# Warm-up matmuls, split first weight load, earlier first score tile, and a reordered schedule for the tail and last tile of a raw Bass cross-attention kernel

A Trainium2 kernel in raw Bass, reviewed for correctness before it was run.

## The reference

~~~python
import numpy as np
import jax
import jax.numpy as jnp
def _softmax(x, axis=-1):
    return jax.nn.softmax(x, axis=axis)
def _gelu(x):
    return jax.nn.gelu(x, approximate=True)
def _silu(x):
    return jax.nn.silu(x)
def _sigmoid(x):
    return jax.nn.sigmoid(x)
def _layernorm(x, axis=-1, eps=1e-05):
    m = jnp.mean(x, axis=axis, keepdims=True)
    v = jnp.var(x, axis=axis, keepdims=True)
    return (x - m) / jnp.sqrt(v + eps)
def _scatter_add(tgt, idx, src, axis=0):
    return tgt.at[idx].add(src)
def _segment_sum(src, seg, n):
    return jax.ops.segment_sum(src, seg, n)
kernel_name = 'mk_xattn_seq_d1_seqx_r2_5eebc4'
def setup_inputs(seed: int=0):
    np.random.seed(seed)
    _w = jnp.asarray
    def _rec_inputs():
        import jax
        import jax.numpy as jnp
        _rk = jax.random.key(seed)
        x = -0.0009896 + 1 * jax.random.normal(jax.random.fold_in(_rk, 1), (2, 2048, 512), jnp.float32)
        _lenS = 2048 - jax.random.randint(jax.random.fold_in(_rk, 7), (2,), 0, max(1, 2048 // 4) + 1, jnp.int32)
        _lenS2 = 77 - jax.random.randint(jax.random.fold_in(_rk, 8), (2,), 0, max(1, 77 // 4) + 1, jnp.int32)
        _ctx_768P = jax.random.normal(jax.random.fold_in(_rk, 11), (2, 16, 384), jnp.float32)
        _ctx_768c = jax.random.dirichlet(jax.random.fold_in(_rk, 511), 0.3 * jnp.ones((16,), jnp.float32), (2, 77))
        _ctx_768t = jnp.einsum('bsk,bkd->bsd', _ctx_768c, _ctx_768P)
        _ctx_768t = _ctx_768t * jax.lax.rsqrt(jnp.mean(jnp.square(_ctx_768t)) + 1e-12) * 0.953939
        ctx_768 = 0.00095986 + 0.999812 * (_ctx_768t + 0.3 * jax.random.normal(jax.random.fold_in(_rk, 611), (2, 77, 384), jnp.float32))
        _validS = jnp.arange(2048)[None, :] < _lenS[:, None]
        _validS2 = jnp.arange(77)[None, :] < _lenS2[:, None]
        _causal = jnp.tril(jnp.ones((2048, 2048), dtype=bool))
        mask_BxS2_if1 = jnp.where(jnp.ones((2, 77), dtype=bool), 1, 0).astype(jnp.int32)
        return (x, ctx_768, mask_BxS2_if1)
    x, ctx_768, mask_BxS2_if1 = _rec_inputs()
    def _L0_xattn_setup():
        import jax, jax.numpy as jnp
        import numpy as np
        import math
        H = 8
        D = 512
        D_I = 512
        D_L = 384
        EPS = 1e-05
        key = jax.random.key(seed)
        ks = jax.random.split(key, 8)
        B, NQ, NK = (8, 196, 128)
        img_embed = jax.random.normal(ks[0], (B, NQ, D_I), dtype=jnp.float32)
        sent_embed = jax.random.normal(ks[1], (B, NK, D_L), dtype=jnp.float32)
        atten_mask = jnp.ones((B, NK), dtype=jnp.int32)
        Wq = jax.random.normal(ks[2], (D_I, H * D), dtype=jnp.float32) * (1.0 / math.sqrt(D_I))
        Wk = jax.random.normal(ks[3], (D_L, H * D), dtype=jnp.float32) * (1.0 / math.sqrt(D_L))
        Wv = jax.random.normal(ks[4], (D_L, H * D), dtype=jnp.float32) * (1.0 / math.sqrt(D_L))
        Wo = jax.random.normal(ks[5], (H * D, D_I), dtype=jnp.float32) * (1.0 / math.sqrt(H * D))
        gamma = jnp.ones((D_I,), dtype=jnp.float32)
        beta = jnp.zeros((D_I,), dtype=jnp.float32)
        return {'img_embed': img_embed, 'sent_embed': sent_embed, 'atten_mask': atten_mask, 'Wq': Wq, 'Wk': Wk, 'Wv': Wv, 'Wo': Wo, 'gamma': gamma, 'beta': beta}
    _L0_xattn_all = _L0_xattn_setup()
    _L0_xattn_in = {k: v for k, v in _L0_xattn_all.items() if k in ('Wq', 'Wk', 'Wv', 'Wo', 'gamma', 'beta')}
    del _L0_xattn_all
    return {'x': x, 'ctx_768': ctx_768, 'mask_BxS2_if1': mask_BxS2_if1, 'L0_xattn_Wq': _L0_xattn_in['Wq'], 'L0_xattn_Wk': _L0_xattn_in['Wk'], 'L0_xattn_Wv': _L0_xattn_in['Wv'], 'L0_xattn_Wo': _L0_xattn_in['Wo'], 'L0_xattn_gamma': _L0_xattn_in['gamma'], 'L0_xattn_beta': _L0_xattn_in['beta']}
def reference(x, ctx_768, mask_BxS2_if1, L0_xattn_Wq, L0_xattn_Wk, L0_xattn_Wv, L0_xattn_Wo, L0_xattn_gamma, L0_xattn_beta):
    import jax
    import jax.numpy as jnp
    def _L0_xattn_ref(img_embed, sent_embed, atten_mask, Wq, Wk, Wv, Wo, gamma, beta):
        import jax, jax.numpy as jnp
        import numpy as np
        import math
        H = 8
        D = 512
        D_I = 512
        D_L = 384
        EPS = 1e-05
        B = img_embed.shape[0]
        Q = (img_embed @ Wq).reshape(B, -1, H, D).transpose(0, 2, 1, 3)
        K = (sent_embed @ Wk).reshape(B, -1, H, D).transpose(0, 2, 1, 3)
        V = (sent_embed @ Wv).reshape(B, -1, H, D).transpose(0, 2, 1, 3)
        score = jnp.einsum('bhqd,bhkd->bhqk', Q, K) / math.sqrt(D)
        mask = (atten_mask != 0)[:, None, None, :]
        score = jnp.where(mask, score, -jnp.inf)
        attn = jax.nn.softmax(score, axis=-1)
        ctx = jnp.einsum('bhqk,bhkd->bqhd', attn, V).reshape(B, -1, H * D)
        out = ctx @ Wo + img_embed
        mu = jnp.mean(out, axis=-1, keepdims=True)
        var = jnp.var(out, axis=-1, keepdims=True)
        return (out - mu) * jax.lax.rsqrt(var + EPS) * gamma + beta
    x = _L0_xattn_ref(x, ctx_768, mask_BxS2_if1, L0_xattn_Wq, L0_xattn_Wk, L0_xattn_Wv, L0_xattn_Wo, L0_xattn_gamma, L0_xattn_beta)
    return x
_drawn_inputs = setup_inputs
def setup_inputs(seed=0):
    import zlib
    import numpy as np
    out = dict(_drawn_inputs(seed))
    spreads = {'L0_xattn_gamma': (1.0, 0.2), 'L0_xattn_beta': (0.0, 0.1)}
    factors = {}
    for name, (base, spread) in spreads.items():
        noise = np.random.default_rng([zlib.crc32(name.encode()), seed]).standard_normal(out[name].shape)
        drawn = base * np.exp(spread * noise) if base else spread * noise
        out[name] = jnp.asarray(drawn.astype(out[name].dtype))
    for name, factor in factors.items():
        out[name] = (out[name] * factor).astype(out[name].dtype)
    return out
~~~

## The kernel before

This version passed the check below.

~~~python
from contextlib import ExitStack
import concourse.bass as bass
from concourse import mybir
F32 = mybir.dt.float32
F32R = mybir.dt.float32r
I32 = mybir.dt.int32
ALU = mybir.AluOpType
ACT = mybir.ActivationFunctionType
AX_X = mybir.AxisListType.X
P = 128
EPS = 1e-5
DMA_INC = 16
HALF_LOWEST = -3.0e38
class Shapes:
    def __init__(self, x_tiles, ctx_t, w_proj, w_out, mask):
        self.tiles = x_tiles.shape[0]
        self.model_t = x_tiles.shape[2]
        self.model = self.model_t * P
        self.ctx_t = ctx_t.shape[1]
        self.toks = ctx_t.shape[2]
        self.batches, self.keys = mask.shape
        self.heads = w_proj.shape[0]
        self.dim = w_proj.shape[3]
        self.dim_t = self.dim // P
        self.row = self.heads * self.keys
        self.half = self.row // 2
        self.key_t = -(-self.row // P)
        self.per_batch = self.tiles // self.batches
        assert self.toks == self.batches * self.keys and self.half <= 512 and self.heads % 2 == 0
        assert 2 * self.toks <= 512 and self.model <= 512 and self.dim_t % 2 == 0 and self.model_t % 2 == 0
        assert self.batches == 2
    def key_rows(self, j):
        return min(P, self.row - j * P)
def transposes_after(s):
    plan, j = [], 0
    for h in range(s.heads + 1):
        ready = []
        while j < s.key_t and j * P + s.key_rows(j) <= s.keys * h:
            ready += [(j, b) for b in range(s.batches)]
            j += 1
        plan.append(ready)
    return plan
def build(nc, x_tiles, x_rows, ctx_t, wk, wq_t, wv, wo, mask, gamma, beta, out):
    s = Shapes(x_tiles, ctx_t, wk, wo, mask)
    T, H, USES = s.tiles, s.heads, 2 * s.heads
    W_RING, X_RING, XS_RING, OUT_RING = 3, 3, 3, 3
    CHUNK = 2
    CHUNKS = T // CHUNK
    plan = transposes_after(s)
    groups = [g for part in plan for g in part]
    group_no = {g: n for n, g in enumerate(groups)}
    with ExitStack() as stack:
        def sb(name, shape, dt=F32):
            return stack.enter_context(nc.sbuf_tensor(name, shape, dt))
        def sem(name):
            return stack.enter_context(nc.semaphore(name))
        ctx_sb = sb("ctx_sb", [P, s.ctx_t, s.toks])
        identity = sb("identity", [P, P])
        gamma_sb = sb("gamma_sb", [P, s.model])
        beta_sb = sb("beta_sb", [P, s.model])
        mask_sb = sb("mask_sb", [P, s.toks], I32)
        mask_low = sb("mask_low", [P, s.toks])
        mask_bias = sb("mask_bias", [P, s.batches, s.row])
        minus_half = sb("minus_half", [P, 1])
        w_proj_sb = [sb(f"w_proj{n}", [P, s.ctx_t, s.dim]) for n in range(W_RING)]
        w_out_sb = [sb(f"w_out{n}", [P, s.dim_t, s.model]) for n in range(W_RING)]
        kv_t = [sb(f"kv_t{n}", [P, s.dim_t, s.toks]) for n in range(2)]
        a_hi = sb("a_hi", [P, s.model_t, s.batches, s.row], F32R)
        a_lo = sb("a_lo", [P, s.model_t, s.batches, s.row], F32R)
        vw_hi = sb("vw_hi", [P, s.batches, s.key_t, s.model], F32R)
        vw_lo = sb("vw_lo", [P, s.batches, s.key_t, s.model], F32R)
        xt_in = [sb(f"xt_in{n}", [P, CHUNK, s.model]) for n in range(X_RING)]
        x_in = [sb(f"x_in{n}", [P, CHUNK, s.model]) for n in range(X_RING)]
        xt_hi = [sb(f"xt_hi{n}", [P, s.model_t, P], F32R) for n in range(XS_RING)]
        xt_lo = [sb(f"xt_lo{n}", [P, s.model_t, P], F32R) for n in range(XS_RING)]
        masked = sb("masked", [P, s.row])
        prob = [sb(f"prob{n}", [P, s.row]) for n in range(2)]
        neg_max = [sb(f"neg_max{n}", [P, H]) for n in range(2)]
        sums = [sb(f"sums{n}", [P, H]) for n in range(2)]
        inv_sums = sb("inv_sums", [P, H])
        stats = sb("stats", [P, 6])
        mean_var = [sb(f"mean_var{n}", [P, 2]) for n in range(2)]
        var_eps = sb("var_eps", [P, 1])
        rstd = sb("rstd", [P, 1])
        with nc.sbuf_tensor("vw_t", [P, s.model_t, s.batches, s.row], F32) as vw_t:
            pass
        pt_hi = [sb(f"pt_hi{n}", [P, s.key_t, P], F32R) for n in range(2)]
        pt_lo = [sb(f"pt_lo{n}", [P, s.key_t, P], F32R) for n in range(2)]
        resid = sb("resid", [P, s.model])
        centred = [sb(f"centred{n}", [P, s.model]) for n in range(2)]
        out_sb = [sb(f"out_sb{n}", [P, s.model]) for n in range(OUT_RING)]
        pairs = [stack.enter_context(nc.psum_tensor(f"pair{n}", [P, 2, 512], F32)) for n in range(4)]
        ps_scores = pairs[0:2]
        ps_pt = pairs[2]
        ps_out = pairs[3]
        ps_proj = pairs[0]
        ps_outp = pairs[2]
        ps_vw = pairs[3]
        ld_ctx, ld_small = sem("ld_ctx"), sem("ld_small")
        ld_w_proj = [sem(f"ld_w_proj{n}") for n in range(W_RING)]
        ld_w_out = [sem(f"ld_w_out{n}") for n in range(W_RING)]
        ld_xt = [sem(f"ld_xt{n}") for n in range(X_RING)]
        ld_x = [sem(f"ld_x{n}") for n in range(X_RING)]
        stored = [sem(f"stored{n}") for n in range(OUT_RING)]
        pe_proj, pe_outp, pe_vw = sem("pe_proj"), sem("pe_outp"), sem("pe_vw")
        pe_scores, pe_pt, pe_out = sem("pe_scores"), sem("pe_pt"), sem("pe_out")
        act_kv, act_a_hi, act_vw_hi = sem("act_kv"), sem("act_a_hi"), sem("act_vw_hi")
        act_xt_hi, act_exp, act_pt_hi = sem("act_xt_hi"), sem("act_exp"), sem("act_pt_hi")
        dve_mask = sem("dve_mask")
        dve_a_lo, dve_vw_t, dve_vw_lo = sem("dve_a_lo"), sem("dve_vw_t"), sem("dve_vw_lo")
        dve_masked, dve_max, dve_inv, dve_prob = sem("dve_masked"), sem("dve_max"), sem("dve_inv"), sem("dve_prob")
        dve_pt_lo, dve_resid, dve_stats, dve_mv = sem("dve_pt_lo"), sem("dve_resid"), sem("dve_stats"), sem("dve_mv")
        dve_centred = sem("dve_centred")
        pool_const, pool_xt_lo = sem("pool_const"), sem("pool_xt_lo")
        pool_ve, pool_rstd, pool_scaled, pool_out = sem("pool_ve"), sem("pool_rstd"), sem("pool_scaled"), sem("pool_out")
        def use(n, ring):
            return DMA_INC * (n // ring + 1)
        def slab(psum_pair, bank):
            return psum_pair[:, bank, 0:2 * s.toks]
        def by_batch(ap):
            return ap.rearrange("p (m b k) -> p m b k", m=2, b=s.batches)
        def head_cols(t, bank, h):
            return t[:, 2 * bank:2 * bank + 2, :, h * s.keys:(h + 1) * s.keys]
        block = stack.enter_context(nc.Block())
        @block.sync
        def _(sp):
            xt_v = x_tiles.rearrange("t p k q -> p t (k q)")
            x_v = x_rows.rearrange("(t p) n -> p t n", p=P)
            def load_xt(c):
                if c >= X_RING:
                    sp.wait_ge(act_xt_hi, CHUNK * (c - X_RING + 1))
                    sp.wait_ge(pool_xt_lo, CHUNK * (c - X_RING + 1))
                sp.dma_start(xt_in[c % X_RING][:, :, :], xt_v[:, CHUNK * c:CHUNK * (c + 1), :])\
                  .then_inc(ld_xt[c % X_RING], DMA_INC)
            def load_x(c):
                if c >= X_RING:
                    sp.wait_ge(dve_resid, CHUNK * (c - X_RING + 1))
                sp.dma_start(x_in[c % X_RING][:, :, :], x_v[:, CHUNK * c:CHUNK * (c + 1), :])\
                  .then_inc(ld_x[c % X_RING], DMA_INC)
            sp.dma_start(ctx_sb[:, :, :], ctx_t).then_inc(ld_ctx, DMA_INC)
            for u in range(USES):
                h = u % H
                proj, outw = (wk, wq_t) if u < H else (wv, wo)
                if u >= W_RING:
                    sp.wait_ge(pe_proj, 2 * (u - W_RING + 1))
                sp.dma_start(w_proj_sb[u % W_RING][:, :, :], proj[h]).then_inc(ld_w_proj[u % W_RING], DMA_INC)
                if u >= W_RING:
                    sp.wait_ge(pe_outp, 2 * (u - W_RING + 1))
                sp.dma_start(w_out_sb[u % W_RING][:, :, :], outw[h]).then_inc(ld_w_out[u % W_RING], DMA_INC)
                if H // 2 <= u < H // 2 + X_RING:
                    load_xt(u - H // 2)
                    load_x(u - H // 2)
            for i in range(T + OUT_RING):
                if i % CHUNK == 0 and X_RING + i // CHUNK < CHUNKS:
                    load_xt(X_RING + i // CHUNK)
                if i % CHUNK == 0 and i >= 2 * CHUNK and X_RING <= i // CHUNK + 1 < CHUNKS:
                    load_x(i // CHUNK + 1)
                t = i - OUT_RING
                if t >= 0:
                    sp.wait_ge(pool_out, t + 1)
                    sp.dma_start(out[t * P:(t + 1) * P, :], out_sb[t % OUT_RING][:, :])\
                      .then_inc(stored[t % OUT_RING], DMA_INC)
            for n in range(OUT_RING):
                sp.wait_ge(stored[n], DMA_INC * len(range(n, T, OUT_RING)))
        @block.tensor
        def _(pe):
            def project(u):
                pe.wait_ge(ld_w_proj[u % W_RING], use(u, W_RING))
                w = w_proj_sb[u % W_RING]
                for m in range(s.dim_t):
                    bank, at = m // 2, (m % 2) * s.toks
                    if m % 2 == 0 and u > 0:
                        pe.wait_ge(act_kv, 2 * (u - 1) + bank + 1)
                    for k in range(s.ctx_t):
                        mm = pe.matmul(ps_proj[:, bank, at:at + s.toks], w[:, k, m * P:(m + 1) * P],
                                       ctx_sb[:, k, :], start=(k == 0), stop=(k == s.ctx_t - 1))
                    if m % 2:
                        mm.then_inc(pe_proj, 1)
            def out_product(u):
                pe.wait_ge(ld_w_out[u % W_RING], use(u, W_RING))
                pe.wait_ge(act_kv, 2 * (u + 1))
                w = w_out_sb[u % W_RING]
                for m in range(s.model_t):
                    bank, at = m // 2, (m % 2) * s.toks
                    if m % 2 == 0 and u > 0:
                        if u <= H:
                            pe.wait_ge(dve_a_lo, 2 * (u - 1) + bank + 1)
                        else:
                            pe.wait_ge(dve_vw_t, 2 * (u - 1 - H) + bank + 1)
                    for k in range(s.dim_t):
                        mm = pe.matmul(ps_outp[:, bank, at:at + s.toks], w[:, k, m * P:(m + 1) * P],
                                       kv_t[u % 2][:, k, :], start=(k == 0), stop=(k == s.dim_t - 1))
                    if m % 2:
                        mm.then_inc(pe_outp, 1)
            def transpose_vw(h):
                for j, b in plan[h]:
                    n, rows = group_no[j, b], s.key_rows(j)
                    pe.wait_ge(dve_vw_t, 2 * h)
                    if n >= 2:
                        pe.wait_ge(dve_vw_lo, n - 1)
                    for m in range(s.model_t):
                        mm = pe.transpose(ps_vw[0:rows, b, m * P:(m + 1) * P],
                                          vw_t[:, m, b, j * P:j * P + rows], identity[:, :])
                    mm.then_inc(pe_vw, 1)
            def scores(i):
                b = i // s.per_batch
                pe.wait_ge(act_xt_hi, i + 1)
                pe.wait_ge(pool_xt_lo, i + 1)
                if i >= 2:
                    pe.wait_ge(dve_masked, i - 1)
                hi, lo = xt_hi[i % XS_RING], xt_lo[i % XS_RING]
                passes = [(hi, a_hi), (hi, a_lo), (lo, a_hi)]
                for k in range(s.model_t):
                    for n, (xs, a) in enumerate(passes):
                        for half in range(2):
                            mm = pe.matmul(ps_scores[i % 2][:, half, 0:s.half], xs[:, k, :],
                                           a[:, k, b, half * s.half:(half + 1) * s.half],
                                           start=(k == 0 and n == 0),
                                           stop=(k == s.model_t - 1 and n == len(passes) - 1))
                mm.then_inc(pe_scores, 1)
            def transpose_prob(i):
                pe.wait_ge(dve_prob, i + 1)
                if i >= 1:
                    pe.wait_ge(dve_pt_lo, 2 * i)
                for j in range(s.key_t):
                    rows = s.key_rows(j)
                    mm = pe.transpose(ps_pt[0:rows, j // 4, (j % 4) * P:(j % 4 + 1) * P],
                                      prob[i % 2][:, j * P:j * P + rows], identity[:, :])
                mm.then_inc(pe_pt, 1)
            def out_rows(i):
                b = i // s.per_batch
                pe.wait_ge(dve_pt_lo, 2 * (i + 1))
                if i >= 2:
                    pe.wait_ge(dve_resid, i - 1)
                hi, lo = pt_hi[i % 2], pt_lo[i % 2]
                passes = [(hi, vw_hi), (hi, vw_lo), (lo, vw_hi)]
                for j in range(s.key_t):
                    rows = s.key_rows(j)
                    for n, (ps, v) in enumerate(passes):
                        mm = pe.matmul(ps_out[:, i % 2, 0:s.model], ps[0:rows, j, :], v[0:rows, b, j, :],
                                       start=(j == 0 and n == 0),
                                       stop=(j == s.key_t - 1 and n == len(passes) - 1))
                mm.then_inc(pe_out, 1)
            pe.wait_ge(ld_ctx, DMA_INC)
            project(0)
            for u in range(USES):
                if u + 1 < USES:
                    project(u + 1)
                out_product(u)
                if u == H:
                    pe.wait_ge(pool_const, 2)
                if u >= H:
                    transpose_vw(u - H)
            pe.wait_ge(dve_a_lo, 2 * H)
            scores(0)
            transpose_vw(H)
            for i in range(1, T + 2):
                if i < T:
                    scores(i)
                if i - 1 < T:
                    if i == 1:
                        pe.wait_ge(dve_vw_t, 2 * H)
                    transpose_prob(i - 1)
                if i >= 2:
                    if i == 2:
                        pe.wait_ge(dve_vw_lo, len(groups))
                    out_rows(i - 2)
        @block.scalar
        def _(act):
            act.dma_start(mask_sb[:, :], mask.rearrange("b k -> (b k)").partition_broadcast(P)).then_inc(ld_small, DMA_INC)
            act.dma_start(gamma_sb[:, :], gamma.partition_broadcast(P)).then_inc(ld_small, DMA_INC)
            act.dma_start(beta_sb[:, :], beta.partition_broadcast(P)).then_inc(ld_small, DMA_INC)
            def copy_kv(u):
                scale = float(s.dim) ** -0.5 if u < H else 1.0
                if u >= 2:
                    act.wait_ge(pe_outp, 2 * (u - 1))
                for bank in range(2):
                    act.wait_ge(pe_proj, 2 * u + bank + 1)
                    act.activation(kv_t[u % 2][:, 2 * bank:2 * bank + 2, :],
                                   slab(ps_proj, bank).rearrange("p (m k) -> p m k", m=2),
                                   ACT.Copy, scale=scale).then_inc(act_kv, 1)
            def split_a(u):
                for bank in range(2):
                    act.wait_ge(pe_outp, 2 * u + bank + 1)
                    act.activation(head_cols(a_hi, bank, u), by_batch(slab(ps_outp, bank)), ACT.Copy)\
                       .then_inc(act_a_hi, 1)
            def split_vw(h):
                for j, b in plan[h]:
                    rows = s.key_rows(j)
                    act.wait_ge(pe_vw, group_no[j, b] + 1)
                    act.activation(vw_hi[0:rows, b, j, :], ps_vw[0:rows, b, 0:s.model], ACT.Copy)\
                       .then_inc(act_vw_hi, 1)
            def split_xt(i):
                c = i // CHUNK
                act.wait_ge(ld_xt[c % X_RING], use(c, X_RING))
                if i >= XS_RING:
                    act.wait_ge(pe_scores, i - XS_RING + 1)
                act.activation(xt_hi[i % XS_RING][:, :, :],
                               xt_in[c % X_RING][:, i % CHUNK, :].rearrange("p (k q) -> p k q", q=P),
                               ACT.Copy).then_inc(act_xt_hi, 1)
            def exps(i):
                act.wait_ge(dve_max, i + 1)
                for h in range(H):
                    cols = slice(h * s.keys, (h + 1) * s.keys)
                    e = act.activation(prob[i % 2][:, cols], masked[:, cols], ACT.Exp,
                                       bias=neg_max[i % 2][:, h:h + 1], accum_out=sums[i % 2][:, h:h + 1])
                e.then_inc(act_exp, 1)
            def split_pt(i):
                act.wait_ge(pe_pt, i + 1)
                if i >= 2:
                    act.wait_ge(pe_out, i - 1)
                full = s.row // P
                act.activation(pt_hi[i % 2][:, 0:full, :],
                               ps_pt[:, 0, :].rearrange("p (j q) -> p j q", q=P), ACT.Copy).then_inc(act_pt_hi, 1)
                act.activation(pt_hi[i % 2][0:s.row % P, full, :], ps_pt[0:s.row % P, 1, 0:P],
                               ACT.Copy).then_inc(act_pt_hi, 1)
            copy_kv(0)
            for u in range(USES):
                if u + 1 < USES:
                    copy_kv(u + 1)
                if u < H:
                    split_a(u)
                else:
                    split_vw(u - H)
                if u == H:
                    split_xt(0)
                    split_xt(1)
            exps(0)
            split_xt(2)
            split_vw(H)
            for i in range(1, T + 1):
                split_pt(i - 1)
                if i < T:
                    exps(i)
                if i + 2 < T:
                    split_xt(i + 2)
        @block.vector
        def _(dve):
            dve.wait_ge(ld_small, 3 * DMA_INC)
            dve.tensor_scalar(mask_low[:, :], mask_sb[:, :], 0.0, HALF_LOWEST, ALU.is_equal, ALU.mult)\
               .then_inc(dve_mask, 1)
            dve.wait_ge(dve_mask, 1)
            low = mask_low[:, :].rearrange("p (b k) -> p b k", b=s.batches).unsqueeze(2)\
                .to_broadcast([P, s.batches, H, s.keys])
            dve.tensor_tensor(mask_bias[:, :, :].rearrange("p b (h k) -> p b h k", h=H), low, low, ALU.add)\
               .then_inc(dve_mask, 1)
            def split_a(u):
                for bank in range(2):
                    dve.wait_ge(act_a_hi, 2 * u + bank + 1)
                    dve.tensor_tensor(head_cols(a_lo, bank, u), by_batch(slab(ps_outp, bank)),
                                      head_cols(a_hi, bank, u).bitcast(F32), ALU.subtract).then_inc(dve_a_lo, 1)
            def copy_vw_t(h):
                for bank in range(2):
                    dve.wait_ge(pe_outp, 2 * (H + h) + bank + 1)
                    dve.tensor_copy(head_cols(vw_t, bank, h), by_batch(slab(ps_outp, bank))).then_inc(dve_vw_t, 1)
            def split_vw(h):
                for j, b in plan[h]:
                    rows = s.key_rows(j)
                    dve.wait_ge(act_vw_hi, group_no[j, b] + 1)
                    dve.tensor_tensor(vw_lo[0:rows, b, j, :], ps_vw[0:rows, b, 0:s.model],
                                      vw_hi[0:rows, b, j, :].bitcast(F32), ALU.subtract).then_inc(dve_vw_lo, 1)
            def mask_and_max(i):
                b = i // s.per_batch
                dve.wait_ge(pe_scores, i + 1)
                if i >= 1:
                    dve.wait_ge(act_exp, i)
                dve.tensor_tensor(masked[:, :].rearrange("p (a k) -> p a k", a=2), ps_scores[i % 2][:, :, 0:s.half],
                                  mask_bias[:, b, :].rearrange("p (a k) -> p a k", a=2), ALU.add)\
                   .then_inc(dve_masked, 1)
                dve.wait_ge(dve_masked, i + 1)
                dve.tensor_reduce(neg_max[i % 2][:, :], masked[:, :].rearrange("p (h k) -> p h k", h=H), AX_X,
                                  ALU.max, negate=True).then_inc(dve_max, 1)
            def normalise(i):
                dve.wait_ge(act_exp, i + 1)
                dve.reciprocal(inv_sums[:, :], sums[i % 2][:, :]).then_inc(dve_inv, 1)
                dve.wait_ge(dve_inv, i + 1)
                by_head = prob[i % 2][:, :].rearrange("p (h k) -> p h k", h=H)
                dve.tensor_tensor(by_head, by_head, inv_sums[:, :].unsqueeze(2).to_broadcast([P, H, s.keys]),
                                  ALU.mult).then_inc(dve_prob, 1)
            def split_pt(i):
                full = s.row // P
                dve.wait_ge(act_pt_hi, 2 * i + 1)
                dve.tensor_tensor(pt_lo[i % 2][:, 0:full, :], ps_pt[:, 0, :].rearrange("p (j q) -> p j q", q=P),
                                  pt_hi[i % 2][:, 0:full, :].bitcast(F32), ALU.subtract).then_inc(dve_pt_lo, 1)
                dve.wait_ge(act_pt_hi, 2 * i + 2)
                dve.tensor_tensor(pt_lo[i % 2][0:s.row % P, full, :], ps_pt[0:s.row % P, 1, 0:P],
                                  pt_hi[i % 2][0:s.row % P, full, :].bitcast(F32), ALU.subtract)\
                   .then_inc(dve_pt_lo, 1)
            def residual(i):
                c = i // CHUNK
                dve.wait_ge(pe_out, i + 1)
                dve.wait_ge(ld_x[c % X_RING], use(c, X_RING))
                dve.wait_ge(dve_centred, i)
                y = resid[:, :]
                dve.tensor_tensor(y, ps_out[:, i % 2, 0:s.model], x_in[c % X_RING][:, i % CHUNK, :], ALU.add)\
                   .then_inc(dve_resid, 1)
                dve.wait_ge(dve_resid, i + 1)
                dve.bn_stats(stats[:, :], y).then_inc(dve_stats, 1)
                dve.wait_ge(dve_stats, i + 1)
                if i >= 2:
                    dve.wait_ge(pool_out, i - 1)
                mv = mean_var[i % 2]
                dve.bn_aggr(mv[:, :], stats[:, :]).then_inc(dve_mv, 1)
                dve.wait_ge(dve_mv, i + 1)
                dve.scalar_tensor_tensor(out=centred[i % 2][:, :], in0=y, scalar=mv[:, 0:1], in1=gamma_sb[:, :],
                                         op0=ALU.subtract, op1=ALU.mult).then_inc(dve_centred, 1)
            for u in range(USES):
                if u < H:
                    split_a(u)
                else:
                    copy_vw_t(u - H)
                    split_vw(u - H)
            mask_and_max(0)
            normalise(0)
            split_vw(H)
            for i in range(1, T + 2):
                if i < T:
                    mask_and_max(i)
                if i - 1 < T:
                    split_pt(i - 1)
                if i < T:
                    normalise(i)
                if i >= 2:
                    residual(i - 2)
        @block.gpsimd
        def _(pool):
            pool.memset(minus_half[:, :], -0.5)
            pool.memset(identity[:, :], 0.0).then_inc(pool_const, 1)
            pool.wait_ge(pool_const, 1)
            pool.affine_select(out=identity[:, :], in_=identity[:, :], compare_op=ALU.not_equal, fill=1.0, base=0,
                               pattern=[[-1, P]], channel_multiplier=1).then_inc(pool_const, 1)
            pool.wait_ge(pool_const, 2)
            def split_xt(i):
                c = i // CHUNK
                pool.wait_ge(act_xt_hi, i + 1)
                src = xt_in[c % X_RING][:, i % CHUNK, :].rearrange("p (k q) -> p k q", q=P)
                pool.tensor_tensor(xt_lo[i % XS_RING][:, :, :], src, xt_hi[i % XS_RING][:, :, :].bitcast(F32),
                                   ALU.subtract).then_inc(pool_xt_lo, 1)
            def scale_and_shift(i):
                c, o = centred[i % 2][:, :], out_sb[i % OUT_RING][:, :]
                pool.wait_ge(dve_mv, i + 1)
                pool.tensor_scalar(var_eps[:, :], mean_var[i % 2][:, 1:2], EPS, None, ALU.add).then_inc(pool_ve, 1)
                pool.wait_ge(pool_ve, i + 1)
                pool.tensor_tensor(rstd[:, :], var_eps[:, :], minus_half[:, :], ALU.pow).then_inc(pool_rstd, 1)
                pool.wait_ge(pool_rstd, i + 1)
                pool.wait_ge(dve_centred, i + 1)
                pool.tensor_scalar(c, c, rstd[:, 0:1], 1.0, ALU.mult, ALU.mult).then_inc(pool_scaled, 1)
                if i >= OUT_RING:
                    pool.wait_ge(stored[i % OUT_RING], DMA_INC * (i // OUT_RING))
                pool.wait_ge(pool_scaled, i + 1)
                pool.tensor_tensor(o, c, beta_sb[:, :], ALU.add).then_inc(pool_out, 1)
            pool.wait_ge(ld_small, 3 * DMA_INC)
            split_xt(0)
            split_xt(1)
            split_xt(2)
            for i in range(1, T + 2):
                if i + 2 < T:
                    split_xt(i + 2)
                if i >= 2:
                    scale_and_shift(i - 2)
def kernel(x, ctx_768, mask_BxS2_if1, L0_xattn_Wq, L0_xattn_Wk, L0_xattn_Wv, L0_xattn_Wo, L0_xattn_gamma,
           L0_xattn_beta):
    import numpy as np
    import concourse.bacc as bacc
    from concourse.bass_utils import run_bass_kernel_spmd
    batches, queries, model = x.shape
    _, keys, ctx_width = ctx_768.shape
    dim = 512
    heads = L0_xattn_Wk.shape[1] // dim
    x, ctx = np.asarray(x), np.asarray(ctx_768)
    def by_partition(w):
        w = np.asarray(w)
        return w.reshape(w.shape[0] // P, P, heads, dim).transpose(2, 1, 0, 3)
    def tall(w):
        w = np.asarray(w)
        return w.reshape(heads, dim // P, P, w.shape[1]).transpose(0, 2, 1, 3)
    arrays = {
        "x_tiles": x.reshape(batches * queries // P, P, model // P, P).transpose(0, 3, 2, 1),
        "x_rows": x.reshape(batches * queries, model),
        "ctx_t": ctx.reshape(batches * keys, ctx_width // P, P).transpose(2, 1, 0),
        "wk": by_partition(L0_xattn_Wk),
        "wq_t": tall(np.asarray(L0_xattn_Wq).T),
        "wv": by_partition(L0_xattn_Wv),
        "wo": tall(L0_xattn_Wo),
        "mask": np.asarray(mask_BxS2_if1),
        "gamma": np.asarray(L0_xattn_gamma),
        "beta": np.asarray(L0_xattn_beta),
    }
    arrays = {name: np.ascontiguousarray(a) for name, a in arrays.items()}
    nc = bacc.Bacc("TRN2", target_bir_lowering=False, num_devices=1)
    aps = {n: nc.dram_tensor(n, a.shape, mybir.dt.from_np(a.dtype), kind="ExternalInput").ap()
           for n, a in arrays.items()}
    out = nc.dram_tensor("out", (batches * queries, model), F32, kind="ExternalOutput").ap()
    build(nc, out=out, **aps)
    result = run_bass_kernel_spmd(nc, [arrays], core_ids=[0])
    return result.results[0]["out"].reshape(batches, queries, model)
~~~

## The change

The change shortens the idle stretches at the start, the phase boundary and the end of the kernel. Eight bf16 matmuls on zeros run while the first loads are in flight, and the first projection weight arrives in four column blocks so `project(0)` can begin on the first one. `scores(0)` and the mask, max and exps of its softmax move ahead of the last `out_product`, made possible by swapping the two score PSUM pairs. Each residual runs one trip later and ahead of `normalise`, the last trips are unrolled in a tighter order, and the Vector engine finishes the last tile with one fused multiply-add instead of two GpSimd instructions.

~~~diff
--- before.py
+++ after.py
@@ -45,8 +45,9 @@
     T, H, USES = s.tiles, s.heads, 2 * s.heads
     W_RING, X_RING, XS_RING, OUT_RING = 3, 3, 3, 3
     CHUNK = 2
     CHUNKS = T // CHUNK
+    WARM_UP = 8
     plan = transposes_after(s)
     groups = [g for part in plan for g in part]
     group_no = {g: n for n, g in enumerate(groups)}
     with ExitStack() as stack:
@@ -61,8 +62,9 @@
         mask_sb = sb("mask_sb", [P, s.toks], I32)
         mask_low = sb("mask_low", [P, s.toks])
         mask_bias = sb("mask_bias", [P, s.batches, s.row])
         minus_half = sb("minus_half", [P, 1])
+        zeros = sb("zeros", [P, s.model], mybir.dt.bfloat16)
         w_proj_sb = [sb(f"w_proj{n}", [P, s.ctx_t, s.dim]) for n in range(W_RING)]
         w_out_sb = [sb(f"w_out{n}", [P, s.dim_t, s.model]) for n in range(W_RING)]
         kv_t = [sb(f"kv_t{n}", [P, s.dim_t, s.toks]) for n in range(2)]
         a_hi = sb("a_hi", [P, s.model_t, s.batches, s.row], F32R)
@@ -89,15 +91,16 @@
         resid = sb("resid", [P, s.model])
         centred = [sb(f"centred{n}", [P, s.model]) for n in range(2)]
         out_sb = [sb(f"out_sb{n}", [P, s.model]) for n in range(OUT_RING)]
         pairs = [stack.enter_context(nc.psum_tensor(f"pair{n}", [P, 2, 512], F32)) for n in range(4)]
-        ps_scores = pairs[0:2]
+        ps_scores = pairs[1::-1]
         ps_pt = pairs[2]
         ps_out = pairs[3]
         ps_proj = pairs[0]
         ps_outp = pairs[2]
         ps_vw = pairs[3]
         ld_ctx, ld_small = sem("ld_ctx"), sem("ld_small")
+        ld_first = [sem(f"ld_first{m}") for m in range(s.dim_t)]
         ld_w_proj = [sem(f"ld_w_proj{n}") for n in range(W_RING)]
         ld_w_out = [sem(f"ld_w_out{n}") for n in range(W_RING)]
         ld_xt = [sem(f"ld_xt{n}") for n in range(X_RING)]
         ld_x = [sem(f"ld_x{n}") for n in range(X_RING)]
@@ -109,9 +112,9 @@
         dve_mask = sem("dve_mask")
         dve_a_lo, dve_vw_t, dve_vw_lo = sem("dve_a_lo"), sem("dve_vw_t"), sem("dve_vw_lo")
         dve_masked, dve_max, dve_inv, dve_prob = sem("dve_masked"), sem("dve_max"), sem("dve_inv"), sem("dve_prob")
         dve_pt_lo, dve_resid, dve_stats, dve_mv = sem("dve_pt_lo"), sem("dve_resid"), sem("dve_stats"), sem("dve_mv")
-        dve_centred = sem("dve_centred")
+        dve_centred, dve_zero, dve_last = sem("dve_centred"), sem("dve_zero"), sem("dve_last")
         pool_const, pool_xt_lo = sem("pool_const"), sem("pool_xt_lo")
         pool_ve, pool_rstd, pool_scaled, pool_out = sem("pool_ve"), sem("pool_rstd"), sem("pool_scaled"), sem("pool_out")
         def use(n, ring):
             return DMA_INC * (n // ring + 1)
@@ -142,9 +145,14 @@
                 h = u % H
                 proj, outw = (wk, wq_t) if u < H else (wv, wo)
                 if u >= W_RING:
                     sp.wait_ge(pe_proj, 2 * (u - W_RING + 1))
-                sp.dma_start(w_proj_sb[u % W_RING][:, :, :], proj[h]).then_inc(ld_w_proj[u % W_RING], DMA_INC)
+                if u == 0:
+                    for m in range(s.dim_t):
+                        cols = slice(m * P, (m + 1) * P)
+                        sp.dma_start(w_proj_sb[0][:, :, cols], proj[h][:, :, cols]).then_inc(ld_first[m], DMA_INC)
+                else:
+                    sp.dma_start(w_proj_sb[u % W_RING][:, :, :], proj[h]).then_inc(ld_w_proj[u % W_RING], DMA_INC)
                 if u >= W_RING:
                     sp.wait_ge(pe_outp, 2 * (u - W_RING + 1))
                 sp.dma_start(w_out_sb[u % W_RING][:, :, :], outw[h]).then_inc(ld_w_out[u % W_RING], DMA_INC)
                 if H // 2 <= u < H // 2 + X_RING:
@@ -156,19 +164,25 @@
                 if i % CHUNK == 0 and i >= 2 * CHUNK and X_RING <= i // CHUNK + 1 < CHUNKS:
                     load_x(i // CHUNK + 1)
                 t = i - OUT_RING
                 if t >= 0:
-                    sp.wait_ge(pool_out, t + 1)
+                    if t < T - 1:
+                        sp.wait_ge(pool_out, t + 1)
+                    else:
+                        sp.wait_ge(dve_last, 1)
                     sp.dma_start(out[t * P:(t + 1) * P, :], out_sb[t % OUT_RING][:, :])\
                       .then_inc(stored[t % OUT_RING], DMA_INC)
             for n in range(OUT_RING):
                 sp.wait_ge(stored[n], DMA_INC * len(range(n, T, OUT_RING)))
         @block.tensor
         def _(pe):
             def project(u):
-                pe.wait_ge(ld_w_proj[u % W_RING], use(u, W_RING))
+                if u > 0:
+                    pe.wait_ge(ld_w_proj[u % W_RING], use(u if u % W_RING else u - W_RING, W_RING))
                 w = w_proj_sb[u % W_RING]
                 for m in range(s.dim_t):
+                    if u == 0:
+                        pe.wait_ge(ld_first[m], DMA_INC)
                     bank, at = m // 2, (m % 2) * s.toks
                     if m % 2 == 0 and u > 0:
                         pe.wait_ge(act_kv, 2 * (u - 1) + bank + 1)
                     for k in range(s.ctx_t):
@@ -240,32 +254,41 @@
                         mm = pe.matmul(ps_out[:, i % 2, 0:s.model], ps[0:rows, j, :], v[0:rows, b, j, :],
                                        start=(j == 0 and n == 0),
                                        stop=(j == s.key_t - 1 and n == len(passes) - 1))
                 mm.then_inc(pe_out, 1)
+            pe.wait_ge(dve_zero, 1)
+            for _ in range(WARM_UP):
+                pe.matmul(ps_vw[:, 0, 0:s.model], zeros[:, 0:P], zeros[:, :], start=True, stop=True)
             pe.wait_ge(ld_ctx, DMA_INC)
             project(0)
             for u in range(USES):
                 if u + 1 < USES:
                     project(u + 1)
+                if u == USES - 1:
+                    pe.wait_ge(dve_a_lo, 2 * H)
+                    scores(0)
                 out_product(u)
                 if u == H:
                     pe.wait_ge(pool_const, 2)
                 if u >= H:
                     transpose_vw(u - H)
-            pe.wait_ge(dve_a_lo, 2 * H)
-            scores(0)
-            transpose_vw(H)
-            for i in range(1, T + 2):
-                if i < T:
-                    scores(i)
-                if i - 1 < T:
-                    if i == 1:
-                        pe.wait_ge(dve_vw_t, 2 * H)
-                    transpose_prob(i - 1)
+            for i in range(1, T - 1):
+                scores(i)
+                if i == 1:
+                    transpose_vw(H)
+                    pe.wait_ge(dve_vw_t, 2 * H)
+                transpose_prob(i - 1)
+                if i == T - 2:
+                    scores(T - 1)
+                if i == 2:
+                    pe.wait_ge(dve_vw_lo, len(groups))
                 if i >= 2:
-                    if i == 2:
-                        pe.wait_ge(dve_vw_lo, len(groups))
                     out_rows(i - 2)
+            transpose_prob(T - 2)
+            out_rows(T - 3)
+            transpose_prob(T - 1)
+            out_rows(T - 2)
+            out_rows(T - 1)
         @block.scalar
         def _(act):
             act.dma_start(mask_sb[:, :], mask.rearrange("b k -> (b k)").partition_broadcast(P)).then_inc(ld_small, DMA_INC)
             act.dma_start(gamma_sb[:, :], gamma.partition_broadcast(P)).then_inc(ld_small, DMA_INC)
@@ -319,24 +342,28 @@
                 if u + 1 < USES:
                     copy_kv(u + 1)
                 if u < H:
                     split_a(u)
-                else:
+                if u == USES - 1:
+                    exps(0)
+                if u >= H:
                     split_vw(u - H)
                 if u == H:
                     split_xt(0)
                     split_xt(1)
-            exps(0)
-            split_xt(2)
+                    split_xt(2)
             split_vw(H)
-            for i in range(1, T + 1):
+            for i in range(1, T - 1):
                 split_pt(i - 1)
-                if i < T:
-                    exps(i)
+                exps(i)
                 if i + 2 < T:
                     split_xt(i + 2)
+            exps(T - 1)
+            split_pt(T - 2)
+            split_pt(T - 1)
         @block.vector
         def _(dve):
+            dve.memset(zeros[:, :], 0.0).then_inc(dve_zero, 1)
             dve.wait_ge(ld_small, 3 * DMA_INC)
             dve.tensor_scalar(mask_low[:, :], mask_sb[:, :], 0.0, HALF_LOWEST, ALU.is_equal, ALU.mult)\
                .then_inc(dve_mask, 1)
             dve.wait_ge(dve_mask, 1)
@@ -407,22 +434,36 @@
             for u in range(USES):
                 if u < H:
                     split_a(u)
                 else:
+                    if u == USES - 1:
+                        mask_and_max(0)
                     copy_vw_t(u - H)
+                    if u == USES - 1:
+                        normalise(0)
                     split_vw(u - H)
-            mask_and_max(0)
-            normalise(0)
-            split_vw(H)
-            for i in range(1, T + 2):
-                if i < T:
-                    mask_and_max(i)
-                if i - 1 < T:
-                    split_pt(i - 1)
-                if i < T:
-                    normalise(i)
-                if i >= 2:
-                    residual(i - 2)
+            for i in range(1, T - 1):
+                mask_and_max(i)
+                if i == 1:
+                    split_vw(H)
+                split_pt(i - 1)
+                if i >= 3:
+                    residual(i - 3)
+                normalise(i)
+            mask_and_max(T - 1)
+            residual(T - 4)
+            normalise(T - 1)
+            split_pt(T - 2)
+            split_pt(T - 1)
+            residual(T - 3)
+            residual(T - 2)
+            residual(T - 1)
+            dve.wait_ge(pool_rstd, T)
+            dve.wait_ge(dve_centred, T)
+            last = (T - 1) % OUT_RING
+            dve.wait_ge(stored[last], DMA_INC * ((T - 1) // OUT_RING))
+            dve.scalar_tensor_tensor(out=out_sb[last][:, :], in0=centred[(T - 1) % 2][:, :], scalar=rstd[:, 0:1],
+                                     in1=beta_sb[:, :], op0=ALU.mult, op1=ALU.add).then_inc(dve_last, 1)
         @block.gpsimd
         def _(pool):
             pool.memset(minus_half[:, :], -0.5)
             pool.memset(identity[:, :], 0.0).then_inc(pool_const, 1)
@@ -441,8 +482,10 @@
                 pool.wait_ge(dve_mv, i + 1)
                 pool.tensor_scalar(var_eps[:, :], mean_var[i % 2][:, 1:2], EPS, None, ALU.add).then_inc(pool_ve, 1)
                 pool.wait_ge(pool_ve, i + 1)
                 pool.tensor_tensor(rstd[:, :], var_eps[:, :], minus_half[:, :], ALU.pow).then_inc(pool_rstd, 1)
+                if i == T - 1:
+                    return
                 pool.wait_ge(pool_rstd, i + 1)
                 pool.wait_ge(dve_centred, i + 1)
                 pool.tensor_scalar(c, c, rstd[:, 0:1], 1.0, ALU.mult, ALU.mult).then_inc(pool_scaled, 1)
                 if i >= OUT_RING:
~~~

## The check

The check is the build for the chip, then a run in the instruction-level simulator with its race detector on. The run must end, and the outputs must be finite and agree with the reference within bounds. The ways it can end:

A. it passes
B. a data race: two accesses to the same memory (SBUF, PSUM or DRAM) that nothing orders, a PSUM bank conflict among them
C. a semaphore race: a wait that different increments can meet, or an increment or clear that is not ordered with a wait and can change what the wait sees
D. deadlock or hang: instructions wait on each other for ever, whether the build finds the cycle, the simulator stops, or the run times out
E. NaN or inf turns up in an output or on the way
F. wrong values: finite, but they differ from the reference by more than the check allows
G. a read of memory that was never written or still holds another tile's data, or an access out of bounds
H. the build refuses the kernel: no space, an operand or instruction that the hardware rules do not allow, or a check of the builder such as low-precision accumulation
I. the chip stops the program with an error

## The review, before the run

Sizes: T=32, H=8, USES=16, row=616, half=308, key_t=5. `plan` places groups at h=2, 4, 5, 7 and 8, ten in all.

**First weight load.** Each `ld_first[m]` gets one DMA, and `project(0)` waits on it before reading column block m. `ld_w_proj[0]` now first rises at u=3. The wait `use(u if u % W_RING else u - W_RING, W_RING)` gives 16 at u=3 and 32 at u=6, which matches. The u=3 overwrite waits for `pe_proj` 2, after all four blocks are consumed. Safe.

**Warm-up.** `zeros` is fully written before `dve_zero`. The matmuls write pair3 bank 0, whose next writer is a later PE transpose and which nobody reads before then. Safe.

**PSUM swap.** `pairs[1::-1]` puts tile 0 in pair1, which no other phase uses. Tile 1 lands in pair0, which is `ps_proj`. `scores(1)` follows `out_product(15)`, which waited for `act_kv` 32, so ACT has finished reading pair0. Later tiles wait for `dve_masked` i-1.

**Boundary, u=15.**
- `scores(0)` waits for `dve_a_lo` 16, and `split_xt(0..2)` ran on ACT at u=8.
- `out_product(15)` needs `dve_vw_t` 13 and 14, produced at u=14, so DVE stopping in `mask_and_max(0)` closes no cycle.
- `copy_kv(15)` precedes `exps(0)` on ACT.
- `transpose_vw(8)` needs `dve_vw_lo` 7 and 8, given by `split_vw(7)`. It comes before `transpose_prob(0)`.

**Aliased SBUF.** `vw_t` is released at once, so pt_hi, pt_lo, resid, centred and part of out_sb share its bytes. The first write there is `split_pt(0)` after `pe_pt` 1. PE issues that transpose after the last `vw_t` read, and `dve_vw_t` 16 orders the writes.

**Loop.** Trips 1..30 plus the tail, after `scores(0)` and `exps(0)` at u=15, cover every scores, exps, transpose_prob, split_pt, out_rows and residual index once. `residual(i-3)` needs `out_rows(i-3)` from PE's previous trip. `out_rows(i-2)` needs `dve_resid` i-3 from DVE's previous trip. SP's `load_x` and store waits and Pool's `split_xt` still refer to earlier trips or the same one.

**Tail.**
- `scores(31)` needs `dve_masked` 30, from DVE trip 29.
- `exps(31)` overwrites prob[1], last read by `transpose_prob(29)`. ACT already waited for `pe_pt` 30 in `split_pt(29)`.
- `transpose_prob(31)` needs `dve_prob` 32 and `dve_pt_lo` 62. Both come before DVE's `split_pt(31)`.
- `split_pt(31)` needs `pe_out` 30, and `out_rows(29)` is issued before `transpose_prob(31)`.
- `out_rows(31)` needs `dve_resid` 30 from `residual(29)`, whose own wait on PE is only for `pe_out` 30. No cycle.

**Single inv_sums.** `reciprocal(31)` no longer has the PE/ACT chain behind `normalise(30)`. DVE's own wait for `dve_masked` 32 lies between them, and that increment is later in the same in-order engine. The earlier version relied on the same kind of order for `mask_bias`.

**Last tile.** `pool_rstd` reaches 32 because the early return follows that increment. Pool never scales centred[1] for tile 31, so `centred * rstd + beta` applies each factor once. out_sb[1] is free at `stored[1]` 160: ten stores, t=1 to 28. SP's last store waits for `dve_last`; Pool still gives `pool_out` 31 for tile 30. Final store counts 11, 11 and 10 match.

**Space.** SBUF comes to about 208,956 bytes per partition, `zeros` included. The Trainium skill's SBUF page puts usable space near 208 KiB, or 212,992 bytes. It fits, with about 4 KB left.

**Banks.** ACT and DVE read opposite ps_pt banks in their overlapping steps. out_rows alternates ps_out banks behind `dve_resid`. The DVE multiply-add uses SBUF operands starting at partition 0.

Least trust: the unrolled tail, where `exps(31)` and `normalise(31)` run ahead of `split_pt(30)`. Its counts close.

A 91%, B 3%, C 1%, D 2%, E 0.5%, F 1%, G 0.5%, H 1%, I 0%.
Forecast: A

## The result

The version passed the check.

## Which parts matter

Each of these was run through the same check:

- the change without its part at lines 146 to 160 (from `sp.dma_start(w_proj_sb[u % W_RING][:, :, :], proj[h]).then_inc(ld_w_pr`) of the kernel before: deadlocked ("DeadlockException: Deadlock detected! / simulate(): machine quiescent with 65 timeline(s) still parked — deadlock: /   core 0 I-2515: parked on SemWait { wait: SyncWait { sync_type: semaphore, id: 121, ant_name: Some("pe_proj"), wait_mode: sem_ge_imm, wait_value: Some(1), wait_reg: None }, receive_overhead_ns: 8 }")
- the change without its part at lines 168 to 249 (from `pe.wait_ge(ld_w_proj[u % W_RING], use(u, W_RING))`) of the kernel before: deadlocked ("DeadlockException: Deadlock detected! / simulate(): machine quiescent with 65 timeline(s) still parked — deadlock: /   core 0 I-2479: parked on SemWait { wait: SyncWait { sync_type: semaphore, id: 121, ant_name: Some("pe_proj"), wait_mode: sem_ge_imm, wait_value: Some(1), wait_reg: None }, receive_overhead_ns: 8 }")
- the change without its part at lines 328 to 445 (from `exps(0)`) of the kernel before: deadlocked ("DeadlockException: Deadlock detected! / simulate(): machine quiescent with 46 timeline(s) still parked — deadlock: /   core 0 I-2518: parked on SemWait { wait: SyncWait { sync_type: semaphore, id: 121, ant_name: Some("pe_proj"), wait_mode: sem_ge_imm, wait_value: Some(1), wait_reg: None }, receive_overhead_ns: 8 }")

## Why

The check shows that the whole change builds, ends, races nowhere the detector sees, and agrees with the reference. The orders below come from the code; the slips are not run unless a run is named.

**First weight load.** At u=0 SP sends four blocks, each with `.then_inc(ld_first[m], DMA_INC)`. `project(0)` runs `pe.wait_ge(ld_first[m], DMA_INC)` before block m. `ld_w_proj[0]` first rises at SP's u=3, and `use(u if u % W_RING else u - W_RING, W_RING)` makes `project(3)` wait for 16. With the old `use(3, 3)` = 32, PE would stop at `project(3)`, ahead of `out_product(2)`. SP would stop at u=5 on `pe_outp` 6, which `out_product(2)` gives, so it would never reach the u=6 load.

**What the three runs show.** Each leaves out one side of a hand-over made near the start. Every message shows a wait for `pe_proj` 1. The only such wait in the code is ACT's `copy_kv(0)`, a victim waiting behind PE.
- Without lines 146 to 160, `project(0)` waits for `ld_first[0]`, which no DMA raises.
- Without lines 168 to 249, `project(0)` waits for `ld_w_proj[0]` 16. Its first increment is SP's u=3 load, which comes after SP's wait for `pe_proj` 2, and `project(0)` gives that count.
- Without lines 328 to 445, the `zeros` memset is gone. PE's first wait, `pe.wait_ge(dve_zero, 1)`, is never met.

These causes are read from the code; the messages do not name PE's wait.

**PSUM swap.** `scores(0)` now runs after `project(15)` and before `out_product(15)`. Its waits (`dve_a_lo`, `act_xt_hi`, `pool_xt_lo`) do not imply `act_kv` 32, so ACT may still be reading pair0 in `copy_kv(15)`. `ps_scores = pairs[1::-1]` sends tile 0 to pair1, used by scores alone. Tile 1 takes pair0 after `out_product(15)`, whose `pe.wait_ge(act_kv, 2 * (u + 1))` asks for 32. With `pairs[0:2]` kept, nothing would stop `scores(0)` from writing under that read.

**Boundary order.** At u=15 DVE places `mask_and_max(0)` before `copy_vw_t(7)`. PE issues `scores(0)` before `transpose_vw(8)`, which waits for `dve_vw_t` 16 from `copy_vw_t(7)`. Had `scores(0)` stood after `transpose_vw(8)`, the two engines would wait on each other.

**Aliased bytes.** `pt_hi` and `pt_lo` lie over the released `vw_t`. In trip 1 PE runs `transpose_vw(H)` and `pe.wait_ge(dve_vw_t, 2 * H)` before `transpose_prob(0)`. ACT's first write there waits for `pe_pt` 1.

**Tail.** `exps(31)` overwrites prob[1]; ACT's earlier `split_pt(29)` waited for `pe_pt` 30, the last read. `reciprocal(31)` overwrites `inv_sums` without a wait for `dve_prob` 31. Its order rests on `dve_masked` 32, raised by a later instruction of the in-order Vector engine; the pass shows that the detector accepts this. Had DVE placed `residual(31)` before `split_pt(31)`, it would wait for `out_rows(31)`, which needs `dve_pt_lo` 64 from that split.

**Last tile.** Pool returns after raising `pool_rstd` to 32, so centred[1] is scaled once, in the final DVE instruction. That instruction waits for `stored[1]` 160, the ten stores of t=1 to 28. SP's last store waits for `dve_last`. A wait there for `pool_out` 32 would never be met, since Pool raises it only 31 times.

**Not settled.** All three runs stop near the start, so none tests the swap, the boundary order, the aliasing or the tail alone. No speed and no numeric margin is shown.

## On a chip

The pass says nothing of speed. By the Trainium skill's page "TensorE: Matmul & The Clock Gate", eight cold matmuls of 512 columns last about 3.4 µs, one activity window, but that window runs free and a later idle gap can throttle the clock again, so the benefit of the warm-up needs a chip run. How closely float32r products and the GpSimd power match the simulator on silicon is shown by nothing here.

## The review in hindsight

The forecast was right. Two steps decided it: the `ld_w_proj[0]` count, "gives 16 at u=3 and 32 at u=6", and the index-by-index walk of the unrolled tail over PE, ACT and DVE. The review also found a place where a semaphore chain became weaker, `inv_sums`, and named what replaces it.

One line was thin: "SP's `load_x` and store waits and Pool's `split_xt` still refer to earlier trips or the same one." It gave no count, although residual had moved a trip later. For Pool the count closes. Pool's `split_xt(31)` follows `scale_and_shift(26)`, which waits for `dve_mv` 27 from `residual(26)` in DVE trip 29. `scores(31)` is issued in PE trip 30, and nothing DVE does up to trip 29 needs it.

On the PSUM swap it said why pair1 is free, but not that `scores(0)` has no wait on `act_kv` 32, which is the reason the swap is needed.

## What to carry to other kernels

When a load or a hand-over moves to a new semaphore, recount every later wait on the old one and change producer and consumer together; each of the three runs with one side missing deadlocked. The parked wait that a deadlock message prints may be a victim: here the same `pe_proj` wait appeared for three different causes, so walk back to the engine that should have raised it. A deadlock near the start hides everything after it, so such a run proves nothing about the later parts it also leaves out.
